# A change to a kernel

A Trainium2 kernel in raw Bass. Each change is traced through the code before it is run; then its result is given, and at the end why.

## The inputs

From the reference program:

~~~python
kernel_name = 'mk_gnn_ffn_d1_gnn_r8_4c6cfe'
~~~

The reference program's inputs, by name, type and shape:

~~~text
x: float32 [384, 1024]
src: int32 [6144]
dst: int32 [6144]
edge_type_5: int32 [6144]
L0_gnn_edge_type_weights: float32 [4]
L0_gnn_wq: float32 [1024, 1024]
L0_gnn_bq: float32 [1024]
L0_gnn_wk: float32 [1024, 1024]
L0_gnn_bk: float32 [1024]
L0_gnn_wv: float32 [1024, 1024]
L0_gnn_bv: float32 [1024]
L0_gnn_wiq: float32 [1024, 1024]
L0_gnn_biq: float32 [1024]
L0_gnn_wik: float32 [1024, 1024]
L0_gnn_bik: float32 [1024]
L0_gnn_wiv: float32 [1024, 1024]
L0_gnn_biv: float32 [1024]
L0_gnn_wo: float32 [1024, 1024]
L0_gnn_bo: float32 [1024]
L0_ffn_clip_x: float32 [1]
L0_ffn_clip_down: float32 [1]
L0_ffn_w_gate: float32 [352, 1024]
L0_ffn_w_up: float32 [352, 1024]
L0_ffn_w_down: float32 [1024, 352]
~~~

## The kernel

This version passes the check below. Parts that the changes do not touch are left out, as marked.

~~~python
from contextlib import ExitStack
import concourse.bass as bass
from concourse import mybir
P = 128
ALU = mybir.AluOpType
ACT = mybir.ActivationFunctionType
AX = mybir.AxisListType
F32 = mybir.dt.float32
F32R = mybir.dt.float32r
BF16 = mybir.dt.bfloat16
F16 = mybir.dt.float16
I32 = mybir.dt.int32
RING = 4
AHEAD = 2
# ... lines 15 to 18 left out
EPS = 1e-5
HEADS = 16
FEATURE_MAJOR = 5
FFN_JOBS = [("gate_up", 0), ("gate_up", 1), ("gate_up", 2), ("down", 0), ("down", 1)]
def gnn_ffn(nc, x, weights, bias_cols, bo, edge_cols, edge_rows, type_weights, clips, w_gate_up, w_down, out):
    N, F = x.shape
    NT = N // P
    KT = F // P
    HALF = F // 2
    D = F // HEADS
    EC = edge_cols.shape[2]
    SPAN = P // 2
    IT = w_gate_up.shape[0] // 2
    I = w_down.shape[2]
    SCALE = float(D) ** -0.5
# ... lines 34 to 38 left out
    with ExitStack() as ctx:
        def sb(name, shape, dt, stack=ctx):
            return stack.enter_context(nc.sbuf_tensor(name, shape, dt))
        def sem(name):
            return ctx.enter_context(nc.semaphore(name))
        bank = [ctx.enter_context(nc.psum_tensor(f"bank{b}", [P, 512], F32)) for b in range(8)]
        rows = sb("rows", [P, NT, F], F32)
        raw = [sb(f"raw{r}", [P, F], F32) for r in range(RING)]
        w_hi = [sb(f"w_hi{r}", [P, F], F32R) for r in range(RING)]
        w_lo = [sb(f"w_lo{r}", [P, F], F32R) for r in range(RING)]
        mask = sb("mask", [P, NT, N], F32)
        gate_upT = sb("gate_upT", [P, KT, 2, IT * P], BF16)
        with ExitStack() as early:
            classes = sb("classes", [P, NT, N], I32, early)
        downT = sb("downT", [P, IT, F], BF16)
        ident = sb("ident", [P, P], F32)
        ident_b = sb("ident_b", [P, P], BF16)
        ones = sb("ones", [P, P], F32)
        bias = sb("bias", [P, 6, KT], F32)
# ... lines 58 to 64 stand in the diff
        type_w = sb("type_w", [P, 5, 4], F32)
        clip = sb("clip", [P, 4, 2], F32)
        gate_up_scale = sb("gate_up_scale", [P, IT, 2], F32)
        down_scale = sb("down_scale", [P, KT], F32)
        q_inv = sb("q_inv", [P, 4], F32)
        extremes = sb("extremes", [P, NT, 2, 2], F32)
        top = sb("top", [P, 24], F32)
        act_scale = sb("act_scale", [P, 2, IT], F32)
        with ExitStack() as early:
            key_parts = sb("key_parts", [P, 2, 192], I32, early)
# ... lines 75 to 77 left out
            edge_i = sb("edge_i", [P, 3, EC], I32, early)
            edge_f = sb("edge_f", [P, 3, EC], F32, early)
            code = sb("code", [P, 3, EC], F32, early)
            place = sb("place", [P, EC], I32, early)
# ... lines 82 to 94 left out
        k2_hi = sb("k2_hi", [P, KT, N], F32R)
        k2_lo = sb("k2_lo", [P, KT, N], F32R)
        q2_hi = sb("q2_hi", [P, KT, N], F32R)
        q2_lo = sb("q2_lo", [P, KT, N], F32R)
        with ExitStack() as late:
            normed2 = sb("normed2", [P, NT, F], F32, late)
            ffn_out = sb("ffn_out", [P, NT, F], F32, late)
        xT_hi = sb("xT_hi", [P, KT, N], F32R)
        xT_lo = sb("xT_lo", [P, KT, N], F32R)
        v2_hi = xT_hi[:].rearrange("p a b -> p (a b)").rearrange("p (m f) -> p m f", m=NT)
        v2_lo = xT_lo[:].rearrange("p a b -> p (a b)").rearrange("p (m f) -> p m f", m=NT)
        with ExitStack() as early:
            normed = sb("normed", [P, NT, F], F32, early)
# ... lines 108 to 116 stand in the diff
        x_landed = [sem(f"x_landed{m}") for m in range(NT)]
        consts_landed = sem("consts_landed")
        edges_landed = sem("edges_landed")
# ... lines 120 to 122 left out
        ident_ready = sem("ident_ready")
        edge_consts = sem("edge_consts")
# ... lines 125 to 128 left out
        dead_ready = sem("dead_ready")
        hot_ready = sem("hot_ready")
# ... lines 131 to 141 stand in the diff
        xT_ready = sem("xT_ready")
        hi_split = sem("hi_split")
        lo_split = sem("lo_split")
# ... lines 145 to 152 left out
        v2_hi_ready = sem("v2_hi_ready")
        v2_ready = sem("v2_ready")
        scores_done = sem("scores_done")
        scored = sem("scored")
        exp_ready = sem("exp_ready")
# ... lines 158 to 167 left out
        norm2_ready = sem("norm2_ready")
        norm2_turned = sem("norm2_turned")
# ... lines 170 to 185 left out
        out_first = sem("out_first")
        out_second = sem("out_second")
# ... lines 188 to 193 stand in the diff
            return slice(0, P), slice(4 * c, 4 * c + 4), slice(m * P, (m + 1) * P)
        def chunk(p, g, r, j):
# ... lines 196 to 200 left out
        def _(sp):
            for m in range(NT):
# ... lines 203 to 208 stand in the diff
                    sp.wait_ge(lo_split, g * RING + (r + 1 - RING))
                    sp.dma_start(raw[r][:], weights[bass.ds(g * RING + r, 1)].rearrange("a p f -> (a p) f")) \
                        .then_inc(w_landed[r], 16)
            for m in range(NT):
                for h in range(2):
                    s = slice(h * HALF, (h + 1) * HALF)
                    sp.wait_ge((out_first, out_second)[h], m + 1)
                    sp.dma_start(out.rearrange("(m p) f -> p m f", p=P)[:, m, s], rows[:, m, s]).then_inc(stored, 16)
            sp.wait_ge(stored, 16 * NT * 2)
        @block.gpsimd
        def _(pool):
            steps = [0]
            def step(ins):
# ... lines 222 to 247 stand in the diff
                pool.tensor_tensor(rows[:, m, :], rows[:, m, :], bo_all[:], ALU.add).then_inc(residual_ready, 1)
            def load_ffn(j):
# ... lines 250 to 252 left out
                if kind == "gate_up":
                    for g in range(2):
                        pool.dma_start(ffn_raw[:, g * F:(g + 1) * F], w_gate_up[2 * t + g]).then_inc(ffn_landed, 16)
# ... lines 256 to 260 left out
            def ffn_integers(j):
                width, tiles = (F, 2) if FFN_JOBS[j][0] == "gate_up" else (I, 4)
                pool.wait_ge(ffn_scaled, j + 1)
                for g in range(tiles):
                    s = slice(g * width, (g + 1) * width)
                    step(pool.tensor_scalar(ffn_raw[:, s], ffn_raw[:, s], q_inv[:, g:g + 1], ROUND, ALU.mult, ALU.add))
                if j:
                    pool.wait_ge(ffn_turned, j)
                s = slice(0, tiles * width)
                pool.tensor_scalar(ffn_int[:, s], ffn_raw[:, s], -ROUND, 1.0, ALU.add, ALU.mult) \
                    .then_inc(ffn_rounded, 1)
# ... lines 272 to 285 stand in the diff
                    load_ffn(j + 1)
            for h in range(HEADS):
                for m in range(NT):
                    pool.wait_ge(inv_ready, NT * h + m + 1)
                    pool.tensor_scalar(probs[h % 2][:, m, :], probs[h % 2][:, m, :], row_inv[:, h % 2, m:m + 1], 1.0,
                                       ALU.mult, ALU.mult).then_inc(probs_ready, 1)
            pool.wait_ge(scored, NT * HEADS)
            for t in range(KT):
                pool.tensor_scalar(diagonals[:, t * P:(t + 1) * P], ident[:], down_scale[:, t:t + 1], 1.0,
                                   ALU.mult, ALU.mult).then_inc(diagonals_ready, 1)
            for n in range(2 * NT):
                at = piece(n)
                pool.wait_ge(x_clipped, n + 1)
                pool.tensor_scalar(xqT[at], turned[at], -ROUND, 1.0, ALU.add, ALU.mult).then_inc(xq_ready, 1)
# ... lines 300 to 304 left out
        def _(pe):
            def three(out_ap, a_hi, a_lo, b_hi, b_lo, first, last):
                pe.matmul(out_ap, a_hi, b_hi, start=first, stop=False)
                pe.matmul(out_ap, a_hi, b_lo, start=False, stop=False)
                return pe.matmul(out_ap, a_lo, b_hi, start=False, stop=last)
            pe.sem_inc(unit_done, RING)
            pe.sem_inc(y_ready, RING)
            pe.sem_inc(hot_used, HOT_RING)
            pe.wait_ge(ident_ready, 1)
# ... lines 314 to 324 stand in the diff
                    yield bank[MASK_BANK[m]][:, 0:N], loop_code[:], loops[:, m, :]
            def project(p):
                src_hi, src_lo = (xT_hi, xT_lo) if p % 2 == 0 else (yT_hi, yT_lo)
                if p == 0:
                    pe.wait_ge(xT_ready, 2 * NT)
                with pe.Fori(0, GROUPS) as g:
                    for r in range(RING):
                        u = unit(p, g, r)
                        pe.wait_ge(lo_split, u + 1)
# ... lines 334 to 340 left out
                        mm.then_inc(unit_done, 1)
                        if p in (1, 2):
                            for j in range(HOT_CHUNKS):
# ... lines 344 to 348 left out
                                mm.then_inc(hot_used, 1)
            def turn_ffn(j):
                kind, t = FFN_JOBS[j]
                pe.wait_ge(ffn_rounded, j + 1)
                if kind == "gate_up":
                    for g, b in enumerate((4, 7)):
                        if t == 0 and b == 7:
                            pe.wait_ge(classes_ready, 2)
                        into = bank[b][:].bitcast(BF16)
                        for k in range(KT):
                            mm = pe.transpose(into[:, k * P:(k + 1) * P],
                                              ffn_int[:, g * F + k * P:g * F + (k + 1) * P], ident_b[:])
                else:
                    for it in range(IT):
                        into = bank[4 if it < 2 else 7][:].bitcast(BF16)
                        w = min(P, I - it * P)
                        for q in range(4):
                            c = (4 * (it % 2) + q) * P
# ... lines 367 to 372 stand in the diff
            pe.matmul(bank[4][64:64 + SPAN, 0:EC], overridden[64:64 + EC, :], ident_b[64:64 + EC, 64:64 + EC],
                      start=True, stop=True).then_inc(dead_ready, 1)
            pe.wait_ge(edge_consts, 1)
# ... lines 376 to 379 left out
            for into, codes, places in loops_half():
                mm = pe.matmul(into, codes, places, start=False, stop=True)
            mm.then_inc(mask_summed, 1)
# ... lines 383 to 389 left out
            pe.wait_ge(classes_ready, 2 * NT)
            for h in range(2):
                for r in range(RING):
                    pe.wait_ge(lo_split, unit(5, h, r) + 1)
                    for b in range(2):
# ... lines 395 to 398 left out
                        for m in range(NT):
                            if h == 0 and k == 0:
                                pe.wait_ge(y_ready, 4 * KT + RING + m + 1 + RING)
                            n = slice(m * P, (m + 1) * P)
                            mm = three(bank[V2_BANKS[h][m]][:], yT_hi[:, k, n], yT_lo[:, k, n],
                                       w_hi[r][:, s], w_lo[r][:, s], k == 0, k == KT - 1)
                            if k == KT - 1 and m < NT - 1:
                                mm.then_inc(v2_done, 1)
# ... lines 407 to 422 stand in the diff
                else:
                    pe.wait_ge(v2_ready, 2 * NT)
                    pe.wait_ge(ffn_ready, 10)
                for m in range(NT):
                    pe.wait_ge(probs_ready, NT * h + m + 1)
                    for c in range(NT):
                        mm = pe.transpose(bank[3 + c][:, m * P:(m + 1) * P], probs[h % 2][:, m, c * P:(c + 1) * P],
                                          ident[:])
                mm.then_inc(probs_turned, 1)
            def values(h):
# ... lines 433 to 440 left out
                mm.then_inc(values_done, 1)
            def output_unit(r):
                pe.wait_ge(lo_split, unit(6, 0, r) + 1)
                for b in range(2):
                    k = 2 * r + b
                    pe.wait_ge(o_ready, 2 * k + 2)
                    s = slice(b * HALF, (b + 1) * HALF)
                    for m in range(NT):
                        n = slice(m * P, (m + 1) * P)
                        mm = three(bank[m][:], yT_hi[:, k, n], yT_lo[:, k, n], w_hi[r][:, s], w_lo[r][:, s],
                                   k == 0, k == KT - 1)
# ... lines 452 to 463 stand in the diff
            turn_probs(HEADS - 1)
            output_unit(1)
            values(HEADS - 1)
            output_unit(2)
            output_unit(3)
            pe.wait_ge(o_ready, HEADS)
            pe.wait_ge(diagonals_ready, KT)
            for t in range(KT):
                mm = pe.matmul(bank[6 + t // 4][:, t % 4 * P:(t % 4 + 1) * P], ones[:], diagonals[:, t * P:(t + 1) * P],
                               start=True, stop=True)
            mm.then_inc(spread_done, 1)
            pe.wait_ge(pT_ready, NT * HEADS)
            for m in range(NT):
                n = slice(m * P, (m + 1) * P)
                for k in range(KT):
                    if m == 0 and k % 2 == 0:
                        pe.wait_ge(lo_split, unit(6, 1, k // 2) + 1)
                    s = slice(k % 2 * HALF, (k % 2 + 1) * HALF)
                    mm = three(bank[3 + m][:], yT_hi[:, k, n], yT_lo[:, k, n], w_hi[k // 2][:, s], w_lo[k // 2][:, s],
                               k == 0, k == KT - 1)
                mm.then_inc(wo_done, 1)
            def top_as_row(n):
                pe.wait_ge(top_ready, n + 1)
                pe.transpose(bank[7][0:1, 0:P], top[:, n:n + 1], ident[:]).then_inc(top_row, 1)
            def spread_top(n):
                pe.wait_ge(top_one, n + 1)
# ... lines 490 to 505 stand in the diff
                    for k in range(KT):
                        if g == 0 and t == 0 and k % 4 == 0:
                            pe.wait_ge(xq_ready, 2 * NT if k else NT)
                        mm = pe.matmul(bank[GATE_UP_BANKS[g][t]][:, 0:N], gate_upT[:, k, g, t * P:(t + 1) * P],
                                       xqT[:, k, :], start=(k == 0), stop=(k == KT - 1))
                    mm.then_inc(gate_up_done, 1)
            top_as_row(1)
            spread_top(1)
            for m in range(NT):
                for h in range(2):
# ... lines 516 to 521 left out
                    mm.then_inc(down_done, 1)
        @block.scalar
        def _(act):
            def head(p, g, r):
                n = (r + AHEAD) % RING
                groups = g + (p * GROUPS + (r + AHEAD) // RING)
                act.wait_ge(w_landed[n], groups * 16 + 16)
                act.wait_ge(unit_done, unit(p, g, r) + (AHEAD + 1))
                act.activation(w_hi[n][:], raw[n][:], ACT.Copy).then_inc(hi_split, 1)
# ... lines 531 to 547 stand in the diff
            act.wait_ge(act_step, 1)
            act.activation(type_w[:, 2, :], type_w[:, 1, :], ACT.Exp, scale=-1.0).then_inc(act_step, 1)
            act.wait_ge(act_step, 2)
            act.activation(type_w[:, 3, :], type_w[:, 2, :], ACT.Ln, bias=1.0).then_inc(softplus_exp, 1)
            def project(p):
                dst = (yT_hi, q2_hi, yT_hi, k2_hi, yT_hi)[p]
                with act.Fori(0, GROUPS) as g:
                    for r in range(RING):
                        head(p, g, r)
                        act.wait_ge(unit_done, unit(p, g, r) + (1 + RING))
                        act.activation(dst[:, bass.ds(g * RING + r, 1), :].rearrange("p a n -> p (a n)"),
                                       bank[r][:, 0:N], ACT.Identity,
                                       bias=bias[:, p, bass.ds(g * RING + r, 1)]).then_inc(y_hi_ready, 1)
            def take_ffn(j):
                kind, t = FFN_JOBS[j]
                act.wait_ge(ffn_turned, j + 1)
                into = bank[4][:].bitcast(BF16)
                if kind == "gate_up":
                    ins = act.activation(gate_upT[:, :, 0, t * P:(t + 1) * P], into.rearrange("p (k i) -> p k i", k=KT),
                                         ACT.Copy)
                else:
# ... lines 569 to 574 stand in the diff
            take_ffn(0)
            project(3)
            take_ffn(1)
            project(4)
            take_ffn(2)
            act.wait_ge(mask_ready, 1)
            for h in range(2):
                for r in range(RING):
                    head(5, h, r)
                for m in range(NT):
                    if m < NT - 1:
                        act.wait_ge(v2_done, 2 * h + m + 1)
                    else:
                        act.wait_ge(unit_done, unit(5, h, RING - 1) + 1 + RING)
# ... lines 589 to 602 stand in the diff
                    act.activation(pT_hi[:, c, :], bank[3 + c][:, 0:N], ACT.Copy).then_inc(pT_hi_ready, 1)
            def output_head(h):
                a = slice(h % 2 * D, (h % 2 + 1) * D)
# ... lines 606 to 615 stand in the diff
                if i >= 2:
                    output_head(i - 2)
            for r in range(2, RING + AHEAD):
                head(6, r // RING, r % RING)
# ... lines 620 to 630 stand in the diff
            for t in range(IT):
                act.wait_ge(gate_up_done, t + 1)
                act.activation(gate_s[:, t, :], bank[GATE_UP_BANKS[0][t]][:, 0:N], ACT.Sigmoid,
                               scale=act_scale[:, 0, t:t + 1]).then_inc(gate_sigmoid, 1)
        @block.vector
        def _(dve):
            steps = [0]
            def step(ins):
                ins.then_inc(dve_step, 1)
                steps[0] += 1
                dve.wait_ge(dve_step, steps[0])
            def f32(ap):
                return ap.bitcast(F32)
            def tail(p, g, r):
# ... lines 645 to 675 stand in the diff
                                          op0=ALU.mult, op1=ALU.add))
            dve.sem_inc(compared, 1)
            def project(p):
                dst_lo = (yT_lo, q2_lo, yT_lo, k2_lo, yT_lo)[p]
                dst_hi = (yT_hi, q2_hi, yT_hi, k2_hi, yT_hi)[p]
                with dve.Fori(0, GROUPS) as g:
                    for r in range(RING):
# ... lines 683 to 691 left out
                        dve.scalar_tensor_tensor(out=dst_lo[:, c, :].rearrange("p a n -> p (a n)"), in0=bank[r][:, 0:N],
                                                 scalar=bias[:, p, c], in1=f32(dst_hi[:, c, :].rearrange("p a n -> p (a n)")),
                                                 op0=ALU.add, op1=ALU.subtract).then_inc(y_ready, 1)
            def one_hots(p, g, r, j):
# ... lines 696 to 700 left out
                dve.tensor_scalar(dst_hot[b][:], count[:], edge_f[:, 1, c], None, ALU.is_equal).then_inc(hot_ready, 1)
            def find_doubles(g, r):
                w = SPAN // KT
                at = g * (RING * w) + r * w
                n = g * (2 * RING) + 2 * r
                own = keys[:, bass.ds(at, w)].unsqueeze(2).to_broadcast([P, w, P - 1])
                later = bass.AP(keys, at + 1, [[keys.shape[1], P], [1, w], [1, P - 1]])
                dve.wait_ge(compared, n + 1)
# ... lines 709 to 714 stand in the diff
                if kind == "gate_up":
                    view, scale = ffn_raw[:].rearrange("p (t f) -> p t f", t=2), gate_up_scale[:, t, :]
                else:
                    view = ffn_raw[:, 0:4 * I].rearrange("p (t i) -> p t i", t=4)
                    scale = down_scale[:, 4 * t:4 * t + 4]
                n = view.shape[1]
                step(dve.tensor_reduce(scale, view, AX.X, ALU.max, apply_absolute_value=True))
                step(dve.tensor_scalar(scale, scale, 1e-30, 1.0 / QMAX, ALU.max, ALU.mult))
                dve.reciprocal(q_inv[:, 0:n], scale).then_inc(ffn_scaled, 1)
            def take_ffn(j):
                kind, t = FFN_JOBS[j]
                dve.wait_ge(ffn_turned, j + 1)
                into = bank[7][:].bitcast(BF16)
                if kind == "gate_up":
                    ins = dve.tensor_copy(gate_upT[:, :, 1, t * P:(t + 1) * P], into.rearrange("p (k i) -> p k i", k=KT))
                else:
# ... lines 731 to 751 stand in the diff
            ffn_scales(0)
            project(2)
            dve.wait_ge(mask_summed, 1)
            for m in range(NT):
                sums = bank[MASK_BANK[m]][:, 0:N]
                dve.tensor_scalar(classes[:, m, :], sums.bitcast(I32), 3 << 23, 64 << 23, ALU.bitwise_and,
                                  ALU.bitwise_or).then_inc(classes_ready, 1)
                dve.tensor_scalar(mask[:, m, :], sums, 0.0, NO_EDGE, ALU.is_equal, ALU.mult).then_inc(classes_ready, 1)
# ... lines 760 to 771 stand in the diff
            project(4)
# ... lines 773 to 791 stand in the diff
                    dve.wait_ge(scores_done, NT * h + m + 1)
                    if h >= 2:
                        dve.wait_ge(probs_turned, h - 1)
                    dve.tensor_tensor_reduce(out=probs[b][:, m, :], in0=bank[m][:, 0:N], in1=mask[:, m, :],
                                             scale=-SCALE, scalar=3.0e38, op0=ALU.add, op1=ALU.min,
                                             accum_out=neg_max[:, b, m:m + 1]).then_inc(scored, 1)
            def inverse_sums(h, tiles):
                b = h % 2
# ... lines 800 to 805 stand in the diff
                    dve.tensor_tensor(pT_lo[:, c, :], bank[3 + c][:, 0:N], f32(pT_hi[:, c, :]), ALU.subtract) \
                        .then_inc(pT_ready, 1)
            def output_tail(h):
                a = slice(h % 2 * D, (h % 2 + 1) * D)
                dve.wait_ge(o_hi_ready, h + 1)
# ... lines 811 to 829 stand in the diff
                    if h == 0 and m == NT - 1:
                        dve.wait_ge(unit_done, unit(6, 0, RING - 1) + 1 + RING)
# ... lines 832 to 834 left out
                    step(dve.tensor_tensor_reduce(out=rows[:, m, s], in0=bank[3 * h + m][:], in1=rows[:, m, s], scale=1.0,
                                                  scalar=-3.0e38, op0=ALU.add, op1=ALU.max,
                                                  accum_out=extremes[:, m, h, 0:1]))
# ... lines 838 to 853 stand in the diff
            def scale_from_top(n):
                dve.wait_ge(top_all, n + 1)
                step(dve.tensor_scalar(top[:, 4 + n:5 + n], bank[6][:, n:n + 1], clip[:, 3, n:n + 1], 1.0 / QMAX,
                                       ALU.mult, ALU.mult))
                dve.reciprocal(top[:, 6 + n:7 + n], top[:, 4 + n:5 + n]).then_inc(quant_ready, 1)
# ... lines 859 to 869 stand in the diff
            step(ins)
            for n in range(2 * NT):
# ... lines 872 to 905 left out
def kernel(x, src, dst, edge_type_5, L0_gnn_edge_type_weights, L0_gnn_wq, L0_gnn_bq, L0_gnn_wk, L0_gnn_bk, L0_gnn_wv,
# ... lines 907 to 911 left out
    N, F = x.shape
    KT = F // P
    EC = src.shape[0] // P
# ... lines 915 to 920 left out
        tiles = -(-w.shape[0] // P)
# ... lines 922 to 947 left out
~~~

## The check

Each version is built for the chip and then run in the instruction-level simulator with its race detector on. The run must end, and the outputs must be finite and agree with the reference within bounds. A version can fail by a data race, a semaphore race, a deadlock, NaN or inf, wrong values, a read of memory that it has not written, or a refusal by the build. The simulator fills memory that was never written with NaN and refuses most reads of bytes that still belong to an earlier tile.

## Change 1, to the kernel above

~~~diff
--- before.py
+++ after.py
@@ -58,7 +58,7 @@
         bo_all = sb("bo_all", [P, F], F32)
         stats = sb("stats", [P, NT, 2, 6], F32)
         mean_var = sb("mean_var", [P, NT, 2], F32)
-        newton = sb("newton", [P, 5, NT], F32)
+        newton = sb("newton", [P, 6, NT], F32)
         neg_max = sb("neg_max", [P, 2, NT], F32)
         row_sum = sb("row_sum", [P, 2, NT], F32)
         row_inv = sb("row_inv", [P, 2, NT], F32)
@@ -108,9 +108,9 @@
         yT_hi = sb("yT_hi", [P, KT, N], F32R)
         yT_lo = sb("yT_lo", [P, KT, N], F32R)
         with ExitStack() as early:
+            picked = [sb(f"picked{b}", [P, NT, N], F32, early) for b in range(2)]
             ffn_raw = sb("ffn_raw", [P, 2 * F], F32, early)
             ffn_int = sb("ffn_int", [P, 2 * F], BF16, early)
-            picked = sb("picked", [P, NT, N], F32, early)
         probs = [sb(f"probs{b}", [P, NT, N], F32) for b in range(2)]
         pT_hi = sb("pT_hi", [P, NT, N], F32R)
         pT_lo = sb("pT_lo", [P, NT, N], F32R)
@@ -131,11 +131,15 @@
         hot_used = sem("hot_used")
         mask_summed = sem("mask_summed")
         classes_ready = sem("classes_ready")
+        picked_ready = sem("picked_ready")
+        picked_used = sem("picked_used")
+        keys_cleared = sem("keys_cleared")
+        codes_ready = sem("codes_ready")
         softplus_exp = sem("softplus_exp")
-        type_w_ready = sem("type_w_ready")
         mask_ready = sem("mask_ready")
         var_ready = sem("var_ready")
         root_ready = sem("root_ready")
+        std_ready = sem("std_ready")
         norm_ready = sem("norm_ready")
         norm_turned = sem("norm_turned")
         xT_hi_ready = sem("xT_hi_ready")
@@ -188,6 +192,7 @@
         stored = sem("stored")
         MASK_BANK = (7, 5, 6)
         GATE_UP_BANKS = ((0, 1, 2), (3, 4, 5))
+        TURN_ORDER = (0, 1, 3, 4, 2, 5)
         V2_BANKS = ((0, 1, 2), (5, 6, 3))
         def piece(n):
             c, m = n // NT, n % NT
@@ -203,6 +208,11 @@
                 sp.dma_start(rows[:, m, :], x.rearrange("(m p) f -> p m f", p=P)[:, m, :]).then_inc(x_landed[m], 16)
             for r in range(RING):
                 sp.dma_start(raw[r][:], weights[r]).then_inc(w_landed[r], 16)
+            sp.dma_start(edge_i[:], edge_cols.rearrange("a p c -> p a c")).then_inc(edges_landed, 16)
+            sp.wait_ge(keys_cleared, 1)
+            for a in range(2):
+                sp.dma_start(key_parts[0:EC, a, 0:P], edge_rows[a]).then_inc(edges_landed, 16)
+                sp.dma_start(key_parts[64:64 + EC, a, 0:SPAN], edge_rows[a][:, SPAN:P]).then_inc(edges_landed, 16)
             with sp.Fori(1, UNITS // RING) as g:
                 for r in range(RING):
                     sp.wait_ge(hi_split, g * RING + (r + 1 - RING))
@@ -222,26 +232,38 @@
                 ins.then_inc(pool_step, 1)
                 steps[0] += 1
                 pool.wait_ge(pool_step, steps[0])
-            pool.dma_start(type_w[:, 0, :], type_weights.partition_broadcast(P)).then_inc(consts_landed, 16)
-            pool.dma_start(clip[:, 0, :], clips.partition_broadcast(P)).then_inc(consts_landed, 16)
-            pool.dma_start(bias[:], bias_cols).then_inc(consts_landed, 16)
             step(pool.memset(ones[:], 1.0))
             step(pool.affine_select(out=ident[:], in_=ones[:], compare_op=ALU.is_equal, fill=0.0, base=0,
                                     pattern=[[-1, P]], channel_multiplier=1))
             pool.tensor_copy(ident_b[:], ident[:]).then_inc(ident_ready, 1)
-            pool.wait_ge(ident_ready, 1)
-            step(pool.memset(key_parts[:], -1))
-            pool.dma_start(edge_i[:], edge_cols.rearrange("a p c -> p a c")).then_inc(edges_landed, 16)
-            for a in range(2):
-                pool.dma_start(key_parts[0:EC, a, 0:P], edge_rows[a]).then_inc(edges_landed, 16)
-                pool.dma_start(key_parts[64:64 + EC, a, 0:SPAN], edge_rows[a][:, SPAN:P]).then_inc(edges_landed, 16)
+            pool.memset(key_parts[:], -1).then_inc(keys_cleared, 1)
+            pool.dma_start(type_w[:, 0, :], type_weights.partition_broadcast(P)).then_inc(consts_landed, 16)
+            pool.dma_start(clip[:, 0, :], clips.partition_broadcast(P)).then_inc(consts_landed, 16)
+            pool.dma_start(bias[:], bias_cols).then_inc(consts_landed, 16)
+            for u in range(AHEAD):
+                pool.wait_ge(hi_split, u + 1)
+                pool.tensor_tensor(w_lo[u][:], raw[u][:], w_hi[u][:].bitcast(F32), ALU.subtract).then_inc(lo_split, 1)
             pool.dma_start(bo_all[:], bo.partition_broadcast(P)).then_inc(bo_landed, 16)
             step(pool.iota(count[:], [[1, N]], base=0, channel_multiplier=0, allow_small_or_imprecise_dtypes=True))
             step(pool.iota(place[:], [[4, EC]], base=32, channel_multiplier=0))
+            step(pool.tensor_scalar(place[:], place[:], 2.0 ** 23, 1.0, ALU.mult, ALU.mult))
+            pool.wait_ge(ident_ready, 1)
             step(pool.memset(loops[:], 0.0))
             for m in range(NT):
                 step(pool.tensor_copy(loops[:, m, m * P:(m + 1) * P], ident_b[:]))
             pool.tensor_scalar(loop_code[:], ident_b[:], 2.0 ** -97, 1.0, ALU.mult, ALU.mult).then_inc(edge_consts, 1)
+            pool.wait_ge(edges_landed, 16 * 5)
+            step(pool.tensor_copy(edge_f[:], edge_i[:]))
+            kinds = edge_f[:, 2, :]
+            for v, c in ((1.0, 1.0), (2.0, 2.0), (3.0, 4.0)):
+                to = code[:, 0, :] if v == 1.0 else code[:, 1, :]
+                step(pool.tensor_scalar(to, kinds, v, c, ALU.is_equal, ALU.mult))
+                if v != 1.0:
+                    step(pool.tensor_tensor(code[:, 0, :], code[:, 0, :], to, ALU.add))
+            for v, o in ((4.0, ALU.is_ge), (0.0, ALU.is_equal)):
+                step(pool.tensor_scalar(code[:, 1, :], kinds, v, 8.0, o, ALU.mult))
+                step(pool.tensor_tensor(code[:, 0, :], code[:, 0, :], code[:, 1, :], ALU.add))
+            pool.tensor_tensor(code[:, 0, :], code[:, 0, :], place[:].bitcast(F32), ALU.mult).then_inc(codes_ready, 1)
             pool.wait_ge(norm_ready, NT)
             pool.wait_ge(bo_landed, 16)
             for m in range(NT):
@@ -272,14 +294,13 @@
             load_ffn(0)
             ffn_integers(0)
             load_ffn(1)
-            pool.wait_ge(classes_ready, 2 * NT)
-            pool.wait_ge(type_w_ready, 1)
             for j in range(4):
-                step(pool.tensor_scalar(picked[:], classes[:].bitcast(F32), 2.0 ** (j - 63), type_w[:, 4, j:j + 1], ALU.is_equal, ALU.mult))
-                last = pool.tensor_tensor(mask[:], mask[:], picked[:], ALU.add)
-                if j < 3:
-                    step(last)
-            last.then_inc(mask_ready, 1)
+                pool.wait_ge(picked_ready, j + 1)
+                if j:
+                    pool.wait_ge(picked_used, j)
+                pool.tensor_tensor(mask[:], mask[:], picked[j % 2][:], ALU.add).then_inc(picked_used, 1)
+            pool.wait_ge(picked_used, 4)
+            pool.sem_inc(mask_ready, 1)
             for j in range(1, len(FFN_JOBS)):
                 ffn_integers(j)
                 if j < len(FFN_JOBS) - 1:
@@ -314,11 +335,9 @@
             for n in range(2 * NT):
                 m, c = n // 2, n % 2
                 pe.wait_ge(norm_ready, m + 1)
-                if n >= 4:
-                    pe.wait_ge(xT_ready, n - 3)
                 for j in range(4):
                     k = 4 * c + j
-                    mm = pe.transpose(bank[n % 4][:, j * P:(j + 1) * P], normed[:, m, k * P:(k + 1) * P], ident[:])
+                    mm = pe.transpose(bank[2 + n][:, j * P:(j + 1) * P], normed[:, m, k * P:(k + 1) * P], ident[:])
                 mm.then_inc(norm_turned, 1)
             def loops_half():
                 for m in range(NT):
@@ -367,6 +386,16 @@
                             mm = pe.transpose(into[0:w, c:c + P], ffn_int[:, q * I + it * P:q * I + it * P + w],
                                               ident_b[:])
                 mm.then_inc(ffn_turned, 1)
+            def scores(h):
+                a, c = slice(h % 2 * D, (h % 2 + 1) * D), h // 2
+                for m in range(NT):
+                    if h:
+                        pe.wait_ge(scored, NT * (h - 1) + m + 1)
+                    else:
+                        pe.wait_ge(v2_ready, m + 1)
+                    n = slice(m * P, (m + 1) * P)
+                    three(bank[m][:, 0:N], q2_hi[a, c, n], q2_lo[a, c, n], k2_hi[a, c, :], k2_lo[a, c, :],
+                          True, True).then_inc(scores_done, 1)
             project(0)
             pe.wait_ge(compared, 2 * KT + 1)
             pe.matmul(bank[4][0:SPAN, 0:EC], overridden[0:EC, :], ident_b[0:EC, 0:EC], start=True, stop=True)
@@ -407,16 +436,8 @@
                     mm.then_inc(unit_done, 1)
                 pe.wait_ge(ffn_ready, 6 + 2 * h)
                 turn_ffn(3 + h)
-            def scores(h):
-                a, c = slice(h % 2 * D, (h % 2 + 1) * D), h // 2
-                for m in range(NT):
-                    if h:
-                        pe.wait_ge(scored, NT * (h - 1) + m + 1)
-                    else:
-                        pe.wait_ge(v2_ready, m + 1)
-                    n = slice(m * P, (m + 1) * P)
-                    three(bank[m][:, 0:N], q2_hi[a, c, n], q2_lo[a, c, n], k2_hi[a, c, :], k2_lo[a, c, :],
-                          True, True).then_inc(scores_done, 1)
+                if h == 0:
+                    scores(0)
             def turn_probs(h):
                 if h:
                     pe.wait_ge(pT_ready, NT * h)
@@ -452,12 +473,11 @@
                         if k == KT - 1 and m < NT - 1:
                             mm.then_inc(wo_done, 1)
                 mm.then_inc(unit_done, 1)
-            for i in range(HEADS):
+            for i in range(1, HEADS):
                 scores(i)
                 if i >= 2:
                     values(i - 2)
-                if i >= 1:
-                    turn_probs(i - 1)
+                turn_probs(i - 1)
             values(HEADS - 2)
             pe.wait_ge(scored, NT * HEADS)
             output_unit(0)
@@ -490,16 +510,16 @@
                 pe.matmul(bank[6][:, n:n + 1], ones[0:1, :], top[0:1, 2 + n:3 + n], start=True, stop=True) \
                     .then_inc(top_all, 1)
             pe.wait_ge(spread_ready, 2)
-            top_as_row(0)
-            for n in range(2 * NT):
+            for n in TURN_ORDER:
                 c, m = n // NT, n % NT
-                if c == 0:
-                    pe.wait_ge(norm2_ready, m + 1)
+                if n == 2:
+                    top_as_row(0)
+                pe.wait_ge(norm2_ready, m + 1)
                 for j in range(4):
                     k = 4 * c + j
                     mm = pe.transpose(bank[n][:, j * P:(j + 1) * P], normed2[:, m, k * P:(k + 1) * P], ident[:])
                 mm.then_inc(norm2_turned, 1)
-                if n == 0:
+                if n == 2:
                     spread_top(0)
             for g in range(2):
                 for t in range(IT):
@@ -531,17 +551,26 @@
             def head_of_first(u):
                 act.wait_ge(w_landed[u], 16)
                 act.activation(w_hi[u][:], raw[u][:], ACT.Copy).then_inc(hi_split, 1)
-            def root(n):
-                act.wait_ge(var_ready, n + 1)
-                act.activation(newton[:, 1, :], newton[:, 2, :], ACT.Sqrt).then_inc(root_ready, 1)
+            def root(n, m):
+                act.wait_ge(var_ready, NT * n + m + 1)
+                act.activation(newton[:, 1, m:m + 1], newton[:, 2, m:m + 1], ACT.Sqrt).then_inc(root_ready, 1)
+            def normalise(m):
+                act.wait_ge(std_ready, m + 1)
+                act.activation(normed[:, m, :], rows[:, m, :], ACT.Identity, bias=newton[:, 5, m:m + 1],
+                               scale=newton[:, 0, m:m + 1]).then_inc(norm_ready, 1)
+            root(0, 0)
+            normalise(0)
+            root(0, 1)
             head_of_first(0)
-            root(0)
+            root(0, 2)
+            normalise(1)
+            normalise(2)
             head_of_first(1)
             for n in range(2 * NT):
                 m, c = n // 2, n % 2
                 act.wait_ge(norm_turned, n + 1)
                 act.activation(xT_hi[:, 4 * c:4 * c + 4, m * P:(m + 1) * P],
-                               bank[n % 4][:].rearrange("p (k n) -> p k n", k=4), ACT.Copy).then_inc(xT_hi_ready, 1)
+                               bank[2 + n][:].rearrange("p (k n) -> p k n", k=4), ACT.Copy).then_inc(xT_hi_ready, 1)
             act.wait_ge(consts_landed, 48)
             act.activation(clip[:, 1, :], clip[:, 0, :], ACT.Exp, scale=-1.0).then_inc(softplus_exp, 1)
             act.activation(type_w[:, 1, :], type_w[:, 0, :], ACT.Abs).then_inc(act_step, 1)
@@ -569,6 +598,12 @@
                     ins = act.activation(downT[:, 0:2, 4 * t * P:4 * (t + 1) * P],
                                          into.rearrange("p (t f) -> p t f", t=2), ACT.Copy)
                 ins.then_inc(ffn_ready, 1)
+            def exponentials(h, tiles):
+                b = h % 2
+                for m in tiles:
+                    act.wait_ge(scored, NT * h + m + 1)
+                    act.activation(probs[b][:, m, :], probs[b][:, m, :], ACT.Exp, bias=neg_max[:, b, m:m + 1],
+                                   scale=-1.0, accum_out=row_sum[:, b, m:m + 1]).then_inc(exp_ready, 1)
             project(0)
             project(1)
             project(2)
@@ -589,14 +624,8 @@
                     act.activation(v2_hi[:, m, h * HALF:(h + 1) * HALF], bank[V2_BANKS[h][m]][:], ACT.Copy) \
                         .then_inc(v2_hi_ready, 1)
                 take_ffn(3 + h)
-            head(6, 0, 0)
-            head(6, 0, 1)
-            def exponentials(h, tiles):
-                b = h % 2
-                for m in tiles:
-                    act.wait_ge(scored, NT * h + m + 1)
-                    act.activation(probs[b][:, m, :], probs[b][:, m, :], ACT.Exp, bias=neg_max[:, b, m:m + 1],
-                                   scale=-1.0, accum_out=row_sum[:, b, m:m + 1]).then_inc(exp_ready, 1)
+                if h == 0:
+                    exponentials(0, range(NT))
             def probs_head(h):
                 act.wait_ge(probs_turned, h + 1)
                 for c in range(NT):
@@ -606,10 +635,12 @@
                 act.wait_ge(values_done, h + 1)
                 act.activation(yT_hi[a, h // 2, :], bank[6 + h % 2][a, 0:N], ACT.Identity,
                                bias=bias[a, 5, h // 2:h // 2 + 1]).then_inc(o_hi_ready, 1)
-            for i in range(HEADS + 2):
+            for i in range(1, HEADS + 2):
                 if i < HEADS:
                     exponentials(i, range(NT - 1))
-                if 1 <= i <= HEADS:
+                if i <= AHEAD:
+                    head(6, 0, i - 1)
+                if i <= HEADS:
                     probs_head(i - 1)
                 if i < HEADS:
                     exponentials(i, (NT - 1,))
@@ -620,11 +651,12 @@
             act.wait_ge(spread_done, 1)
             for b in range(2):
                 act.activation(spread[:, b * HALF:(b + 1) * HALF], bank[6 + b][:], ACT.Copy).then_inc(spread_ready, 1)
-            root(1)
+            for m in range(NT):
+                root(1, m)
             act.activation(clip[:, 1, :], clip[:, 0, :], ACT.Sigmoid).then_inc(softplus_exp, 1)
             act.wait_ge(quant_ready, 1)
             for n in range(2 * NT):
-                act.wait_ge(norm2_turned, n + 1)
+                act.wait_ge(norm2_turned, TURN_ORDER.index(n) + 1)
                 act.activation(turned[piece(n)],
                                bank[n][:].rearrange("p (k n) -> p k n", k=4), ACT.Identity, bias=top[:, 8:9],
                                scale=top[:, 6:7]).then_inc(x_rounded, 1)
@@ -645,31 +677,33 @@
                 n = (r + AHEAD) % RING
                 dve.wait_ge(hi_split, unit(p, g, r) + (AHEAD + 1))
                 dve.tensor_tensor(w_lo[n][:], raw[n][:], f32(w_hi[n][:]), ALU.subtract).then_inc(lo_split, 1)
-            def inverse_std(n):
-                y, root, v, t, u = (newton[:, i, :] for i in range(5))
-                dve.tensor_scalar(v, mean_var[:, :, 1], EPS, None, ALU.add).then_inc(var_ready, 1)
-                dve.wait_ge(root_ready, n + 1)
+            def variance(n, m):
+                step(dve.bn_aggr(mean_var[:, m, :], stats[:, m, :, :]))
+                dve.tensor_scalar(newton[:, 2, m:m + 1], mean_var[:, m, 1:2], EPS, None, ALU.add).then_inc(var_ready, 1)
+            def inverse_std(n, m):
+                y, root, v, t, u = (newton[:, i, m:m + 1] for i in range(5))
+                dve.wait_ge(root_ready, NT * n + m + 1)
                 step(dve.reciprocal(y, root))
                 step(dve.scalar_tensor_tensor(out=t, in0=y, scalar=-0.5, in1=y, op0=ALU.mult, op1=ALU.mult))
                 step(dve.tensor_tensor(u, t, v, ALU.mult))
                 step(dve.scalar_tensor_tensor(out=y, in0=u, scalar=1.5, in1=y, op0=ALU.add, op1=ALU.mult))
-            for m in range(NT):
-                dve.wait_ge(x_landed[m], 16)
-                for h in range(2):
-                    step(dve.bn_stats(stats[:, m, h, :], rows[:, m, h * HALF:(h + 1) * HALF]))
-                step(dve.bn_aggr(mean_var[:, m, :], stats[:, m, :, :]))
-            inverse_std(0)
-            for m in range(NT):
-                dve.tensor_scalar(normed[:, m, :], rows[:, m, :], mean_var[:, m, 0:1], newton[:, 0, m:m + 1],
-                                  ALU.subtract, ALU.mult).then_inc(norm_ready, 1)
-            for u in range(AHEAD):
-                dve.wait_ge(hi_split, u + 1)
-                dve.tensor_tensor(w_lo[u][:], raw[u][:], f32(w_hi[u][:]), ALU.subtract).then_inc(lo_split, 1)
+            def shift(m):
+                dve.scalar_tensor_tensor(out=newton[:, 5, m:m + 1], in0=mean_var[:, m, 0:1], scalar=-1.0,
+                                         in1=newton[:, 0, m:m + 1], op0=ALU.mult, op1=ALU.mult).then_inc(std_ready, 1)
+            for m in range(NT + 1):
+                if m < NT:
+                    dve.wait_ge(x_landed[m], 16)
+                    dve.bn_stats(stats[:, m, 0, :], rows[:, m, 0:HALF])
+                    step(dve.bn_stats(stats[:, m, 1, :], rows[:, m, HALF:F]))
+                    variance(0, m)
+                if m:
+                    inverse_std(0, m - 1)
+                    shift(m - 1)
             for n in range(2 * NT):
                 m, c = n // 2, n % 2
                 dve.wait_ge(xT_hi_ready, n + 1)
                 at = (slice(0, P), slice(4 * c, 4 * c + 4), slice(m * P, (m + 1) * P))
-                dve.tensor_tensor(xT_lo[at], bank[n % 4][:].rearrange("p (k n) -> p k n", k=4), f32(xT_hi[at]),
+                dve.tensor_tensor(xT_lo[at], bank[2 + n][:].rearrange("p (k n) -> p k n", k=4), f32(xT_hi[at]),
                                   ALU.subtract).then_inc(xT_ready, 1)
             dve.wait_ge(edges_landed, 16 * 5)
             step(dve.scalar_tensor_tensor(out=keys[:], in0=key_parts[:, 0, :], scalar=float(N), in1=key_parts[:, 1, :],
@@ -709,6 +743,11 @@
                 dve.tensor_tensor(same[:], own, later, ALU.is_equal).then_inc(compared, 1)
                 dve.wait_ge(compared, n + 2)
                 dve.tensor_reduce(overridden[:, bass.ds(at, w)], same[:], AX.X, ALU.max).then_inc(compared, 1)
+            def pick(j):
+                if j >= 2:
+                    dve.wait_ge(picked_used, j - 1)
+                dve.tensor_scalar(picked[j % 2][:], classes[:].bitcast(F32), 2.0 ** (j - 63), type_w[:, 4, j:j + 1],
+                                  ALU.is_equal, ALU.mult).then_inc(picked_ready, 1)
             def ffn_scales(j):
                 kind, t = FFN_JOBS[j]
                 dve.wait_ge(ffn_landed, 32 * (j + 1))
@@ -731,21 +770,9 @@
                     w = I - 2 * P
                     ins = dve.tensor_copy(downT[0:w, 2, 4 * t * P:4 * (t + 1) * P], into[0:w, 0:4 * P])
                 ins.then_inc(ffn_ready, 1)
-            step(dve.tensor_copy(edge_f[:], edge_i[:]))
-            kinds = edge_f[:, 2, :]
-            for v, c in ((1.0, 1.0), (2.0, 2.0), (3.0, 4.0)):
-                to = code[:, 0, :] if v == 1.0 else code[:, 1, :]
-                step(dve.tensor_scalar(to, kinds, v, c, ALU.is_equal, ALU.mult))
-                if v != 1.0:
-                    step(dve.tensor_tensor(code[:, 0, :], code[:, 0, :], to, ALU.add))
-            for v, o in ((4.0, ALU.is_ge), (0.0, ALU.is_equal)):
-                step(dve.tensor_scalar(code[:, 1, :], kinds, v, 8.0, o, ALU.mult))
-                step(dve.tensor_tensor(code[:, 0, :], code[:, 0, :], code[:, 1, :], ALU.add))
-            dve.wait_ge(edge_consts, 1)
-            step(dve.tensor_scalar(place[:], place[:], 23, None, ALU.logical_shift_left))
-            step(dve.tensor_tensor(code[:, 0, :], code[:, 0, :], place[:].bitcast(F32), ALU.mult))
             project(0)
             dve.wait_ge(dead_ready, 1)
+            dve.wait_ge(codes_ready, 1)
             step(dve.tensor_scalar(code[:, 1, :], bank[4][:, 0:EC], -1.0, 1.0, ALU.mult, ALU.add))
             step(dve.tensor_tensor(code[:, 2, :], code[:, 0, :], code[:, 1, :], ALU.mult))
             project(1)
@@ -760,12 +787,16 @@
             dve.wait_ge(softplus_exp, 2)
             step(dve.tensor_scalar(type_w[:, 4, :], type_w[:, 0, :], 0.0, None, ALU.max))
             step(dve.tensor_tensor(type_w[:, 4, :], type_w[:, 4, :], type_w[:, 3, :], ALU.add))
-            dve.tensor_scalar(type_w[:, 4, :], type_w[:, 4, :], 1.0 / SCALE, None, ALU.mult).then_inc(type_w_ready, 1)
+            step(dve.tensor_scalar(type_w[:, 4, :], type_w[:, 4, :], 1.0 / SCALE, None, ALU.mult))
+            pick(0)
+            pick(1)
             step(dve.tensor_scalar(clip[:, 2, :], clip[:, 1, :], 1.0, None, ALU.add))
             step(dve.reciprocal(clip[:, 3, :], clip[:, 2, :]))
             step(dve.memset(top[:, 8:9], ROUND))
             take_ffn(0)
             ffn_scales(1)
+            pick(2)
+            pick(3)
             project(3)
             take_ffn(1)
             ffn_scales(2)
@@ -773,19 +804,6 @@
             take_ffn(2)
             ffn_scales(3)
             dve.wait_ge(mask_ready, 1)
-            for h in range(2):
-                for r in range(RING):
-                    tail(5, h, r)
-                for m in range(NT):
-                    s = slice(h * HALF, (h + 1) * HALF)
-                    dve.wait_ge(v2_hi_ready, NT * h + m + 1)
-                    dve.tensor_tensor(v2_lo[:, m, s], bank[V2_BANKS[h][m]][:], f32(v2_hi[:, m, s]), ALU.subtract) \
-                        .then_inc(v2_ready, 1)
-                take_ffn(3 + h)
-                if h == 0:
-                    ffn_scales(4)
-            tail(6, 0, 0)
-            tail(6, 0, 1)
             def masked_max(h):
                 b = h % 2
                 for m in range(NT):
@@ -800,6 +818,19 @@
                 for m in tiles:
                     dve.wait_ge(exp_ready, NT * h + m + 1)
                     dve.reciprocal(row_inv[:, b, m:m + 1], row_sum[:, b, m:m + 1]).then_inc(inv_ready, 1)
+            for h in range(2):
+                for r in range(RING):
+                    tail(5, h, r)
+                for m in range(NT):
+                    s = slice(h * HALF, (h + 1) * HALF)
+                    dve.wait_ge(v2_hi_ready, NT * h + m + 1)
+                    dve.tensor_tensor(v2_lo[:, m, s], bank[V2_BANKS[h][m]][:], f32(v2_hi[:, m, s]), ALU.subtract) \
+                        .then_inc(v2_ready, 1)
+                take_ffn(3 + h)
+                if h == 0:
+                    ffn_scales(4)
+                    masked_max(0)
+                    inverse_sums(0, range(NT))
             def probs_tail(h):
                 for c in range(NT):
                     dve.wait_ge(pT_hi_ready, NT * h + c + 1)
@@ -811,19 +842,24 @@
                 dve.scalar_tensor_tensor(out=yT_lo[a, h // 2, :], in0=bank[6 + h % 2][a, 0:N],
                                          scalar=bias[a, 5, h // 2:h // 2 + 1], in1=f32(yT_hi[a, h // 2, :]),
                                          op0=ALU.add, op1=ALU.subtract).then_inc(o_ready, 1)
-            for i in range(HEADS + 3):
+            for i in range(1, HEADS + 3):
                 if i < HEADS:
                     masked_max(i)
+                if i <= AHEAD:
+                    tail(6, 0, i - 1)
                 if i >= 3:
                     output_tail(i - 3)
                 if i < HEADS:
                     inverse_sums(i, range(NT - 1))
-                if 1 <= i <= HEADS:
+                if i <= HEADS:
                     probs_tail(i - 1)
                 if i < HEADS:
                     inverse_sums(i, (NT - 1,))
             for r in range(2, RING + AHEAD):
                 tail(6, r // RING, r % RING)
+            def normalise(m):
+                dve.tensor_scalar(normed2[:, m, :], rows[:, m, :], mean_var[:, m, 0:1], newton[:, 0, m:m + 1],
+                                  ALU.subtract, ALU.mult).then_inc(norm2_ready, 1)
             for h in range(2):
                 for m in range(NT):
                     s = slice(h * HALF, (h + 1) * HALF)
@@ -838,16 +874,15 @@
                     dve.tensor_reduce(extremes[:, m, h, 1:2], rows[:, m, s], AX.X, ALU.min)
                     step(dve.bn_stats(stats[:, m, h, :], rows[:, m, s]))
                     if h == 1:
-                        step(dve.bn_aggr(mean_var[:, m, :], stats[:, m, :, :]))
-            inverse_std(1)
-            ends = extremes[:].rearrange("p m h e -> p m (h e)")
-            step(dve.tensor_tensor(ends, ends, mean_var[:, :, 0:1].to_broadcast([P, NT, 4]), ALU.subtract))
-            step(dve.tensor_tensor(ends, ends, newton[:, 0, :].unsqueeze(2).to_broadcast([P, NT, 4]), ALU.mult))
+                        variance(1, m)
+                        inverse_std(1, m)
+                        ends = extremes[:, m, :, :].rearrange("p h e -> p (h e)")
+                        step(dve.tensor_scalar(ends, ends, mean_var[:, m, 0:1], newton[:, 0, m:m + 1], ALU.subtract,
+                                               ALU.mult))
+                        if m < NT - 1:
+                            normalise(m)
             dve.tensor_reduce(top[:, 0:1], extremes[:].rearrange("p m h e -> p (m h e)"), AX.X, ALU.max,
                               apply_absolute_value=True).then_inc(top_ready, 1)
-            def normalise(m):
-                dve.tensor_scalar(normed2[:, m, :], rows[:, m, :], mean_var[:, m, 0:1], newton[:, 0, m:m + 1],
-                                  ALU.subtract, ALU.mult).then_inc(norm2_ready, 1)
             def top_of_row(n):
                 dve.wait_ge(top_row, n + 1)
                 dve.tensor_reduce(top[0:1, 2 + n:3 + n], bank[7][0:1, 0:P], AX.X, ALU.max).then_inc(top_one, 1)
@@ -859,11 +894,9 @@
                 dve.wait_ge(quant_ready, n + 1)
             def clip_rounded(ap):
                 return dve.tensor_scalar(ap, ap, ROUND + QMAX, ROUND - QMAX - 1.0, ALU.min, ALU.max)
-            normalise(0)
+            normalise(NT - 1)
             top_of_row(0)
-            normalise(1)
             scale_from_top(0)
-            normalise(2)
             for g in range(2):
                 ins = dve.tensor_scalar(act_scale[:, g, :], gate_up_scale[:, :, g], top[:, 4:5], 1.0,
                                         ALU.mult, ALU.mult)
~~~

### Trace

1. Hunks in order.
 - `newton` grows to 6 rows. `picked` becomes two tiles and moves ahead of `ffn_raw`, under `probs`.
 - New semaphores are `picked_ready`, `picked_used`, `keys_cleared`, `codes_ready`, `std_ready`; `type_w_ready` goes. `TURN_ORDER` is added.
 - SP takes over the edge DMAs.
 - Pool takes `w_lo[0..1]`, with its `lo_split` increments, and the edge codes. It accumulates `mask` from `picked[j % 2]`.
 - PE: first turns use banks 2..7; `scores(0)` moves between the V2 halves; the later turns follow `TURN_ORDER`.
 - ACT: per-tile roots, `normalise`, an earlier `exponentials(0)`, and delayed `head(6, 0, *)`.
 - DVE: per-tile variance, `pick`, no edge codes, no `wait_ge(edge_consts, 1)`, an earlier `masked_max(0)`, per-tile second normalisation.

2. First normalisation. DVE runs `variance(0, m)`, then `inverse_std(0, m - 1)`. ACT's `root(0, m)` waits for `var_ready` 1, 2, 3; DVE waits for `root_ready` 1, 2, 3. ACT's order is root 0, normalise 0, root 1, head 0, root 2. `std_ready` 1 needs only root 0, so no cycle forms. `shift` reads a `y` whose writer was stepped. `normalise` computes `rows * y - mean * y`, the wanted value. Pool rewrites `rows` only after `norm_ready` reaches NT.

3. First turns. For n = 0..5 the banks are 2..7, each written once. `project(0)` reuses 2 and 3 after `xT_ready` 6, when DVE has read all six. The removed `n >= 4` wait has nothing left to protect.

4. Edge data. SP waits for `keys_cleared` before writing `key_parts`; consumers wait for all 80 of `edges_landed`, so the five shared DMAs are not told apart by partial counts. `place` takes (32 + 4c) * 2^23, exact in fp32 and equal to the former shift while it fits int32. DVE reads `code`, `edge_f` and `count` after `codes_ready`, waited for following `project(0)`.

5. Who increments `lo_split`? Formerly DVE issued `lo_split` for u = 0, 1 and then for later units, one engine in order. Now Pool runs, for u = 0, 1, `pool.wait_ge(hi_split, u + 1)` and a subtract with `.then_inc(lo_split, 1)`. DVE's `tail(0, 0, 0)` handles unit 2, slot 2: it waits for `hi_split` 3, then increments `lo_split`. Does anything make that increment come after Pool's two?

6. ACT's side: `head(0, 0, 0)` waits for `w_landed[2]` and `unit_done` >= 0 + 3. PE gives `unit_done` RING = 4 at the start, so this passes without any matmul. It does not depend on Pool's subtracts; `hi_split` 3 follows ACT's own heads only.

7. DVE's side before `project(0)`: `x_landed`, `root_ready`, `xT_hi_ready`, `edges_landed` and its own steps. `edges_landed` leads back to Pool only at `keys_cleared`, which precedes the subtracts. `xT_hi_ready` leads through PE to `ident_ready`, also earlier. The removed `dve.wait_ge(edge_consts, 1)` was the wait whose Pool increment stands after the subtracts in the new program; `codes_ready` is waited for only after `project(0)`.

8. The body lines of DVE's `project` that place the tail are left out. Two placements need a look.
 - If the tail precedes the `y_hi_ready` wait, unit 2's increment can be the first one. PE's `wait_ge(lo_split, 1)` for unit 0 can then be met without `w_lo[0]`.
 - If the tail follows unit 0's result, PE must have seen Pool's first increment, yet Pool's second remains unordered. PE's `wait_ge(lo_split, 2)` for unit 1 can be met by one Pool and one DVE increment, with `w_lo[1]` unfinished.
 Either way different increments can meet one PE wait. SP has the same exposure: for g = 1, r = 0 it waits for `lo_split` 1 before it overwrites `raw[0]`, which Pool's subtract may still be reading. That is a data hazard made by the ambiguous count.

9. Could slow arrival of DVE excuse it? In the likely timing Pool finishes while DVE works on `xT_lo` and keys, so values may come out right. Timing is no ordering edge, though. The Trainium skill's overview of the chip says engines run in parallel and synchronise only through semaphores; it gives no cross-engine order from elapsed work.

10. `picked`: `pick(0)` and `pick(1)` fill both slots; `pick(2)` waits for `picked_used` 1 and `pick(3)` for 2. Pool's add j waits for `picked_ready` j + 1 and `picked_used` j. `mask_ready` comes after `picked_used` 4. DVE and ACT wait for it before `probs` or `downT` overwrite `picked` or `classes`. Those bytes are safe.

11. Early scores. `scores(0)` waits for `v2_ready` 1, 2, 3, so banks 0, 1, 2 have been read. V2's second half writes 5, 6, 3. ACT's `exponentials(0)` needs DVE's `masked_max(0)`, placed after `ffn_scales(4)`; Pool's load for job 4 needs `ffn_turned` 3, already given. No cycle. `pT_hi` over `ffn_raw` is guarded by `turn_probs(0)` waiting for `ffn_ready` 10.

12. `head(6, 0, 0)` and `head(6, 0, 1)` at i = 1, 2 need only V2 units done, and PE passed those before `scores(1)`.

13. Second normalisation: `norm2_ready` 1 permits n = 0 and 3, `norm2_ready` 2 permits n = 1 and 4, and each bank has been read by DVE by then. `top_as_row(0)` precedes n = 2, while DVE's `normalise(NT - 1)` depends on nothing from it. ACT's waits are 1, 2, 5, 3, 4, 6, monotone counts that each cover their bank. No fault here.

14. Weighing: buffers, banks and other handshakes hold. The two-engine `lo_split` stream has no printed edge between Pool's first increments and DVE's, and PE's earliest waits use intermediate values. That structural fault exists on every schedule for an ordering check, while wrong `w_lo` data depends on timing. The forecast is a semaphore race on `lo_split`.

Verdict before the run: it fails with a semaphore race (chance of passing: 12 in 100).

### Result

The version failed with a semaphore race.

~~~text
SemaphoreRace: DVE (I-3236) increments semaphore 136:lo_split from 2 to 3 and is not ordered after SP (I-4956)'s wait for it >= 1, which can be met by Pool (I-139) (incremented it to 1) and also by this update: on hardware the wait may pass after either.
~~~

## Trying a fix

Steps 5 and 8 found it: Pool (I-139) supplies count 1, SP (I-4956) waits for >= 1, and DVE (I-3236) makes lo_split 3. DVE must see both Pool increments before its first one; a wait for AHEAD before project(0) supplies that.

~~~diff
--- before.py
+++ after.py
@@ -771,4 +771,5 @@
                     ins = dve.tensor_copy(downT[0:w, 2, 4 * t * P:4 * (t + 1) * P], into[0:w, 0:4 * P])
                 ins.then_inc(ffn_ready, 1)
+            dve.wait_ge(lo_split, AHEAD)
             project(0)
             dve.wait_ge(dead_ready, 1)
~~~

Every DVE increment of lo_split now follows Pool's two, so waits for 1 or 2 on SP and PE have one meaning. Pool's subtracts need only ACT's first two heads, whose DVE inputs precede the new wait, so no cycle forms. The other moved handshakes have one incrementing engine or wait for a full count. The remaining risk is a fault in moved buffers or left-out lines that this race hid. Chance of passing: 87 in 100.

The patched version passed the check.

The run confirms that one wait before `project(0)` orders the two incrementers; the patched version was not run on a chip. It cures the fault and keeps the change whole, but DVE's whole `project(0)` now starts after Pool's second subtract. A wait there on `edge_consts`, whose Pool increment stands after both subtracts, should also do, though it was not run; `ident_ready` and `keys_cleared` come before them and would not. "need only ACT's first two heads" is too narrow: `act.wait_ge(w_landed[u], 16)` also needs SP's weight DMAs, and Pool's earlier steps come first.

## Why change 1 failed

An increment that a wait did not count is safe when it is ordered after that wait or after the increments that the wait counted. The simulator's message applies this rule. Before the change, DVE's one queue ordered every increment.

A chip may be harmed as well: `raw[0]` reloaded under Pool's read, or `w_lo[1]` used unfinished. Neither was run.

The trace in hindsight. The forecast was right, by the right cause. Steps 5 to 8 decided it: two engines increment `lo_split`, and neither ACT's heads nor DVE's waits before `project(0)` depend on Pool's subtracts. Of step 8's exposures the result reports SP's; its PE pairs are not in the message.

Step 8 rests on left-out lines for the tail's place in `project`, and steps 6 and 12 on the unseen `unit`. Step 9's "likely timing" is a guess.

Step 2, "`std_ready` 1 needs only root 0", is too narrow: DVE's queue places `variance(0, 1)`, and so `x_landed[1]`, before `shift(0)`. Step 6, "`hi_split` 3 follows ACT's own heads only", is false as written: before `project(0)` ACT also waits for `norm_turned` and for `consts_landed` 48, though neither needs Pool's subtracts. Step 12, "need only V2 units done", is false: `head` also waits for `w_landed[n]`. Step 13, "monotone counts", is false of the waits' order: 1, 2, 5, 3, 4, 6 falls from 5 to 3, though each value does cover its bank.

To carry over. When the first increments of a counting semaphore move to another engine, check that each later increment is ordered after every wait that it could meet, or after the increments which that wait counts. A wait for the full moved count on the engine that makes the later increments is one way; an order that is merely likely by timing is not enough.
